# A change to a kernel

A Trainium2 kernel in raw Bass. Each change is traced through the code before it is run; then its result is given, and at the end why.

## The inputs

From the reference program:

~~~python
kernel_name = 'mk_gnn_ffn_d1_gnn_r32_b158f8'
~~~

The reference program's inputs, by name, type and shape:

~~~text
x: float32 [3125, 256]
src: int32 [50000]
dst: int32 [50000]
edge_weight: float32 [50000]
L0_gnn_w_nbr: float32 [256, 256]
L0_gnn_w_own: float32 [256, 256]
L0_gnn_bias: float32 [256]
L0_ffn_Wr: float32 [256, 8]
L0_ffn_br: float32 [8]
L0_ffn_ln_g: float32 [8, 256]
L0_ffn_ln_b: float32 [8, 256]
L0_ffn_W1: float32 [8, 256, 1024]
L0_ffn_b1: float32 [8, 1024]
L0_ffn_W2: float32 [8, 1024, 256]
L0_ffn_b2: float32 [8, 256]
~~~

## The kernel

This version passes the check below. Parts that the changes do not touch are left out, as marked.

~~~python
from contextlib import ExitStack
import concourse.bass as bass
from concourse import mybir
P = 128
F32 = mybir.dt.float32
I32 = mybir.dt.int32
BF16 = mybir.dt.bfloat16
ALU = mybir.AluOpType
ACT = mybir.ActivationFunctionType
AX = mybir.AxisListType
ds = bass.ds
CHUNKS_PER_GROUP = 7
LAG = 5
EPS = 1e-5
def gnn_moe(nc, x, src_t, dst_t, dst_first, wgt_t, w_nbr, w_own, bias, Wr, br, ln_g, ln_b, W1, b1, W2, b2, out):
    D = x.shape[1]
    NT = x.shape[0] // P
    N = 3125
    NROW = NT * P
    NCH = src_t.shape[1]
    CG = CHUNKS_PER_GROUP
    NG = NCH // CG
    NIT = NG // 2
    E = b1.shape[0]
# ... lines 25 to 30 stand in the diff
    TRASH = NROW
    assert NCH == 2 * NIT * CG and NT == TG * NTG and KD == 2 and MT % 4 == 0
    assert LAG + 2 < NIT < NT + LAG
    ctx = ExitStack()
    with ctx:
        def sb(name, cols, dt=F32, parts=P):
            return ctx.enter_context(nc.sbuf_tensor(name, [parts, cols], dt))
        def bank(name, n=1):
            return ctx.enter_context(nc.psum_tensor(name, [P, n, 512], F32))
        def sem(name):
# ... lines 41 to 48 stand in the diff
        def early(cols):
            cut[0] += cols
            assert cut[0] <= E * KH * D
            return w2_sb[:, cut[0] - cols:cut[0]]
        agg_t = early(KD * AW)
# ... lines 54 to 77 stand in the diff
        eps_sb = sb("eps_sb", 1)
        bias_sb = sb("bias_sb", D)
        br_sb = sb("br_sb", E)
        wr_sb = sb("wr_sb", KD * E)
        lng_sb, lnb_sb = sb("lng_sb", KD * E), sb("lnb_sb", KD * E)
        stat = sb("stat", 2 * TG * 6)
        mv = sb("mv", NT * 2)
# ... lines 85 to 93 stand in the diff
        slot_i = sb("slot_i", 2 * NT, I32)
        part_i = sb("part_i", 4 * NT, I32)
# ... lines 96 to 124 stand in the diff
        staged = [sem(f"staged{k}") for k in range(2)]
        s_ready, group_done, group_added = sem("s_ready"), sem("group_done"), sem("group_added")
        r_gathered = [sem(f"r_gathered{k}") for k in range(CG)]
        r_staged, r_s, r_done, r_added, r_shift = (
            sem("r_staged"), sem("r_s"), sem("r_done"), sem("r_added"), sem("r_shift"))
# ... lines 130 to 133 left out
        z_ready, stat2, var2, std2, rstd2, zn_scale, zn_ready, zn_out = (
            sem("z_ready"), sem("stat2"), sem("var2"), sem("std2"), sem("rstd2"), sem("zn_scale"), sem("zn_ready"),
            sem("zn_out"))
        z_tr, z_copied, logit_done, logit_added = (
            sem("z_tr"), sem("z_copied"), sem("logit_done"), sem("logit_added"))
        carried, pool_carried = sem("carried"), sem("pool_carried")
# ... lines 140 to 151 stand in the diff
        @block.sync
        def _(sp):
            for g in range(NTG):
# ... lines 155 to 158 left out
            sp.dma_start(wown_sb.rearrange("p (k n) -> p k n", k=KD),
                         w_own.rearrange("(k p) n -> p k n", p=P)).then_inc(small_in, 16)
            sp.dma_start(bias_sb[:, :], bias.rearrange("(a n) -> a n", a=1).to_broadcast([P, D])
                         ).then_inc(small_in, 16)
            sp.dma_start(br_sb[:, :], br.rearrange("(a n) -> a n", a=1).to_broadcast([P, E])
                         ).then_inc(small_in, 16)
# ... lines 165 to 193 stand in the diff
                        sp.wait_ge(group_done, 2 * i + half + 1)
                        stage(2 * i + 2 + half, half)
                if tile:
# ... lines 197 to 210 stand in the diff
            n = 0
            for t, v in ((ident, 0.0), (lower, 1.0), (ones, 1.0), (eps_sb, EPS)):
                pool.memset(t[:, :], v).then_inc(pool_step, 1)
# ... lines 214 to 226 left out
            pool.iota(node_id[:, :], [[P, NT]], base=1, channel_multiplier=1,
                      allow_small_or_imprecise_dtypes=True).then_inc(consts_ready, 1)
            pool.iota(trash_id[:, :], [[1, 1]], base=TRASH + 1, channel_multiplier=1,
                      allow_small_or_imprecise_dtypes=True).then_inc(consts_ready, 1)
            pool.iota(early_g[:, NG:2 * NG], [[P, NIT], [0, 2]], base=(1 - LAG) * P, channel_multiplier=0,
                      allow_small_or_imprecise_dtypes=True).then_inc(least_ready, 1)
# ... lines 233 to 239 stand in the diff
                with pool.Fori(0, NT) as w:
                    with pool.Fori(0, NG) as g:
                        pool.wait_ge(r_done, w * NG + g + 1)
                        pool.dma_start(r_stage[:, :], src_t[:, ds(g * CG, CG)]).then_inc(r_staged, 16)
# ... lines 244 to 261 left out
            def rows(a, k):
                if not (isinstance(a, int) and a < 4):
                    pool.wait_ge(m_tr, a - 3)
                pool.tensor_copy(gat_stage[:, k:k + 1], slot_idx[:, ds(a, 1)]).then_inc(m_staged, 1)
                pool.wait_ge(m_staged, a + 1)
                pool.sem_inc(pool_carried, 1)
                pool.indirect_dma_start(
# ... lines 269 to 275 stand in the diff
                if not (isinstance(a, int) and a == 0):
                    pool.wait_ge(m_sum, 16 * a)
# ... lines 278 to 297 stand in the diff
            def step(ins):
# ... lines 299 to 316 stand in the diff
            step(dve.tensor_reduce(n_bad[:, 1:2], early_g[:, 0:NG], AX.X, ALU.add))
            step(dve.tensor_tensor(n_bad[:, 0:1], n_bad[:, 0:1], n_bad[:, 1:2], ALU.add))
            dve.tensor_scalar(n_bad[:, 2:3], n_bad[:, 0:1], -1.0, float(NCH + NG), ALU.mult, ALU.add
                              ).then_inc(edge_tables, 1)
            dve.wait_ge(bad_summed, 1)
# ... lines 322 to 353 stand in the diff
                    s = half * CG + k
                    last = dve.tensor_scalar(S[:, s * P:(s + 1) * P], iota_f[:, :], table[:, ds(c0 + k, 1)],
                                             wgt_sb[:, ds(c0 + k, 1)], ALU.is_equal, ALU.mult)
                last.then_inc(done, 1)
# ... lines 358 to 361 left out
            with dve.If(bad):
                dve.sem_inc(r_added, 1)
                dve.sem_inc(r_shift, 1)
                with dve.Fori(0, NT) as w:
                    with dve.Fori(0, NG) as g:
                        dve.wait_ge(r_done, w * NG + g + 1)
                        dve.wait_ge(r_shift, w + 1)
                        one_hots(rest, g * CG, 0, r_s)
# ... lines 370 to 384 stand in the diff
                dve.wait_ge(nbr_done, t + 1)
                dve.tensor_tensor(at, at, ps_o[:, 0, 0:D], ALU.add).then_inc(half_sum, 1)
                dve.wait_ge(half_sum, t + 1)
                dve.tensor_tensor(at, at, bias_sb[:, :], ALU.add).then_inc(x1_ready, 1)
# ... lines 389 to 394 left out
            def z_of(t):
                dve.wait_ge(std1, t + 1)
                dve.reciprocal(rs2[:, 0:1], rs2[:, 0:1]).then_inc(rstd1, 1)
                dve.wait_ge(rstd1, t + 1)
# ... lines 399 to 409 stand in the diff
            def zn_scale_of(t):
                dve.wait_ge(std2, t + 1)
                dve.reciprocal(rs2[:, 1:2], rs2[:, 1:2]).then_inc(rstd2, 1)
# ... lines 413 to 419 left out
            def iteration(i, chunks, norm, tile):
                if norm:
                    own_norm_of(i - LAG)
                if tile:
                    x1_of(i - LAG - 1)
                if chunks:
                    if not (isinstance(i, int) and i == 0):
                        dve.wait_ge(group_done, 2 * i - 1)
                    one_hots(rel, i * (2 * CG), 0, s_ready)
                if tile:
                    z_of(i - LAG - 1)
                if chunks:
                    if not (isinstance(i, int) and i == 0):
                        dve.wait_ge(group_done, 2 * i)
                    one_hots(rel, i * (2 * CG) + CG, 1, s_ready)
                if tile:
                    zn_scale_of(i - LAG - 1)
                if chunks:
                    for half in range(2):
                        g = 2 * i + half
                        base = dve.value_load(first_sb[0:1, ds(g, 1)], min_val=0, max_val=NROW)
                        dve.wait_ge(group_done, g + 1)
                        if not (isinstance(g, int) and g == 0):
                            dve.wait_ge(group_added, g)
                        sums(base, half, group_added)
                if tile:
                    logits_of(i - LAG - 1)
# ... lines 447 to 494 left out
            cnt, start, tiles, upto, tbase, off = per_e
# ... lines 496 to 510 left out
            for k, mask in enumerate((m1, m2)):
# ... lines 512 to 514 left out
                at = slot_i[:, k * NT:(k + 1) * NT]
                dve.tensor_scalar(part_i[:, 2 * k * NT:(2 * k + 1) * NT], at, 7, None, ALU.arith_shift_right)
                step(dve.tensor_scalar(part_i[:, (2 * k + 1) * NT:(2 * k + 2) * NT], at, P - 1, None, ALU.bitwise_and))
            step(dve.tensor_copy(place[:, :], part_i[:, :]))
            step(dve.tensor_scalar(tile_e[:, :], iota_f[:, 0:MT], tbase[:, 1:2], None, ALU.is_ge))
# ... lines 520 to 547 stand in the diff
                    if n == 0 and not (isinstance(a, int) and a == 0):
# ... lines 549 to 584 stand in the diff
                act.wait_ge(group_added, 2 * t + 2 * LAG)
                act.activation(tile_t[:, 0:KD * P].rearrange("p (k n) -> p k n", k=KD),
                               agg_v[:, :, ds(t * P, P)], ACT.Copy).then_inc(agg_copied, 1)
                act.wait_ge(own_tr, t + 1)
                act.activation(tile_t[:, KD * P:2 * KD * P], ps_t[:, 0, 0:KD * P], ACT.Copy).then_inc(own_copied, 1)
            def iteration(i, norm, tile):
                t = i - LAG - 1
                if tile:
                    act.wait_ge(var1, t + 1)
                    act.activation(rs2[:, 0:1], mv2[:, 1:2], ACT.Sqrt, bias=eps_sb[:, :]).then_inc(std1, 1)
                if norm:
                    copies(i - LAG)
                if tile:
                    act.wait_ge(var2, t + 1)
                    act.activation(rs2[:, 1:2], mv2[:, 3:4], ACT.Sqrt, bias=eps_sb[:, :]).then_inc(std2, 1)
# ... lines 600 to 611 stand in the diff
                iteration(i, True, True)
            def last_copies(t):
# ... lines 614 to 626 left out
            def scaled(a, k):
                e = act.value_load(tile_ei[0:1, ds(a, 1)], min_val=0, max_val=E - 1)
                act.wait_ge(m_tr, a + 1)
                if not (isinstance(a, int) and a < 2):
                    act.wait_ge(m_h, 2 * a - 2)
                for d in range(KD):
                    last = act.activation(xe_t[:, (k * KD + d) * P:(k * KD + d + 1) * P],
                                          ps_t[:, 0, d * P:(d + 1) * P], ACT.Identity,
                                          bias=lnb_sb[:, ds(e + d * E, 1)], scale=lng_sb[:, ds(e + d * E, 1)])
# ... lines 636 to 654 stand in the diff
            pe.wait_ge(consts_ready, 7)
            pe.matmul(ps_l[:, 0, 0:1], ones[:, :], n_bad[:, 2:3], start=True, stop=True).then_inc(bad_summed, 1)
            pe.wait_ge(small_in, 7 * 16)
            def products(half, rows_in, count, ready, count_s, free, count_f, done):
                for k in range(CG):
# ... lines 660 to 665 left out
                    for d in range(KD):
                        last = pe.matmul(ps_agg[:, 2 * half + d, 0:P], G[:, s * D + d * P:s * D + (d + 1) * P],
# ... lines 668 to 678 left out
            def group(i, half):
                first = isinstance(i, int) and i == 0
                products(half, gathered, 16 * i + 16, s_ready, 2 * i + half + 1,
                         group_added, None if first else 2 * i + half - 1, group_done)
            def own_transpose(t):
# ... lines 684 to 686 left out
                for d in range(KD):
                    last = pe.transpose(ps_t[:, 0, d * P:(d + 1) * P], one_tile[:, d * P:(d + 1) * P], ident[:, :])
                last.then_inc(own_tr, 1)
            def node_product(t):
# ... lines 691 to 694 left out
                for j, w in ((0, wnbr_sb), (1, wown_sb)):
                    for d in range(KD):
                        last = pe.matmul(ps_o[:, 0, 0:D], tile_t[:, (j * KD + d) * P:(j * KD + d + 1) * P],
                                         w[:, d * D:(d + 1) * D], start=(j + d == 0), stop=(j + d == KD))
                last.then_inc(nbr_done, 1)
            def z_transpose(t):
# ... lines 701 to 703 left out
                for d in range(KD):
                    last = pe.transpose(ps_l[:, 0, d * P:(d + 1) * P], zt[:, d * P:(d + 1) * P], ident[:, :])
                last.then_inc(z_tr, 1)
            def logits_of(t):
# ... lines 708 to 710 left out
                for d in range(KD):
                    last = pe.matmul(ps_l[:, 1, 0:E], z_t[:, d * P:(d + 1) * P], wr_sb[:, d * E:(d + 1) * E],
                                     start=(d == 0), stop=(d == KD - 1))
                last.then_inc(logit_done, 1)
            def iteration(i, chunks, norm, tile):
                if norm:
                    own_transpose(i - LAG)
                if chunks:
                    group(i, 0)
                if norm:
                    node_product(i - LAG)
                if tile:
                    z_transpose(i - LAG - 1)
                if chunks:
                    group(i, 1)
                if tile:
                    logits_of(i - LAG - 1)
# ... lines 728 to 734 left out
            with pe.Fori(NIT, NT + LAG) as i:
                iteration(i, False, True, True)
            iteration(NT + LAG, False, False, True)
# ... lines 738 to 761 stand in the diff
                    pe.wait_ge(m_xt, a)
                for d in range(KD):
                    last = pe.transpose(ps_t[:, 0, d * P:(d + 1) * P], xe[:, k * D + d * P:k * D + (d + 1) * P],
                                        ident[:, :])
                last.then_inc(m_tr, 1)
            def layer1(a, k, e):
# ... lines 768 to 789 stand in the diff
                    pe.wait_ge(m_gelu, 2 * a + n + 1)
                    if not (isinstance(a, int) and a == 0):
                        pe.wait_ge(m_htc, 2 * a - 1 + n)
                    for j in range(4):
                        last = pe.transpose(ps_ht[:, n, j * P:(j + 1) * P],
# ... lines 795 to 797 left out
            def tile(a, k, rows_ahead):
                if rows_ahead is not None:
                    rows_t(a + 1, (k + 1) % 4, rows_ahead)
                layer1(a, k % 2, expert(a))
                if not (isinstance(a, int) and a == 0):
                    layer2(a - 1, expert(a - 1))
# ... lines 804 to 815 stand in the diff
    import concourse.bacc as bacc
    from concourse.bass_utils import run_bass_kernel_spmd
    n, d = x.shape
    rows = -(-n // P) * P
    per_it = 2 * CHUNKS_PER_GROUP * P
    edges = -(-len(src) // per_it) * per_it
    experts, _, hidden = L0_ffn_W1.shape
# ... lines 823 to 825 left out
    arrays = {
# ... lines 827 to 832 left out
        "Wr": np.ascontiguousarray(np.asarray(L0_ffn_Wr).reshape(-1, P, experts).transpose(1, 0, 2).reshape(P, -1)),
        "br": np.asarray(L0_ffn_br),
# ... lines 835 to 844 stand in the diff
    args = [nc.dram_tensor(k, v.shape, mybir.dt.from_np(v.dtype), kind="ExternalInput").ap()
            for k, v in arrays.items()]
# ... lines 847 to 850 left out
~~~

## The check

Each version is built for the chip and then run in the instruction-level simulator with its race detector on. The run must end, and the outputs must be finite and agree with the reference within bounds. A version can fail by a data race, a semaphore race, a deadlock, NaN or inf, wrong values, a read of memory that it has not written, or a refusal by the build. The simulator fills memory that was never written with NaN and refuses most reads of bytes that still belong to an earlier tile.

## Change 1, to the kernel above

~~~diff
--- before.py
+++ after.py
@@ -25,6 +25,7 @@
     H = b1.shape[1]
     KD, KH = D // P, H // P
     MT = (2 * N + E * (P - 1)) // P
+    SURE = 2 * N // P // 4 * 4
     TG = 5
     NTG = NT // TG
     AW = NROW + P
@@ -41,8 +42,6 @@
             return ctx.enter_context(nc.semaphore(name))
         xn_dram = nc.dram_tensor("xn_dram", [NROW, D], F32).ap()
         ex_dram = nc.dram_tensor("ex_dram", [NROW + P, D], F32).ap()
-        b1s_dram = nc.dram_tensor("b1s_dram", [3, E * H], BF16).ap()
-        b2s_dram = nc.dram_tensor("b2s_dram", [3, E * D], BF16).ap()
         w1_sb = sb("w1_sb", E * KD * H)
         w2_sb = sb("w2_sb", E * KH * D)
         cut = [0]
@@ -54,24 +53,31 @@
         agg_v = agg_t.rearrange("p (k n) -> p k n", k=KD)
         xs = early(NT * D)
         wnbr_sb, wown_sb = early(KD * D), early(KD * D)
-        xg_stage = early(TG * D)
-        b1s_sb = sb("b1s_sb", E * H, BF16, 3)
-        b2s_sb = sb("b2s_sb", E * D, BF16, 3)
+        b2_sb = sb("b2_sb", E * D)
+        b1_sb = sb("b1_sb", E * H)
+        cut_b = [0]
+        def early_b(cols):
+            cut_b[0] += cols
+            assert cut_b[0] <= E * H
+            return b1_sb[:, cut_b[0] - cols:cut_b[0]]
+        S = early_b(2 * CG * P)
+        wgt_sb = early_b(NCH)
+        rel = early_b(NCH)
+        rest = early_b(NCH)
+        inside = early_b(NCH)
+        one_tile = early_b(D)
+        tile_t = early_b(2 * KD * P)
+        zt, zn, z_t = early_b(D), early_b(D), early_b(KD * P)
+        xg_stage = [early_b(TG * D), early(TG * D)]
         G = sb("G", 2 * CG * D)
-        S = sb("S", 2 * CG * P)
         dst_sb = sb("dst_sb", NCH, I32)
         first_sb = sb("first_sb", NG, I32)
-        wgt_sb = sb("wgt_sb", NCH)
-        rel = sb("rel", NCH)
-        rest = sb("rest", NCH)
-        inside = sb("inside", NCH)
         early_g = sb("early_g", 2 * NG)
         idx_stage, r_stage = sb("idx_stage", 2 * CG, I32), sb("r_stage", CG, I32)
         n_bad = sb("n_bad", 3)
         good = sb("good", 1)
         bad_i = sb("bad_i", 1, I32)
         ident, iota_f, ones, lower = sb("ident", P), sb("iota_f", P), sb("ones", P), sb("lower", P)
-        ones3 = sb("ones3", P, BF16, 3)
         iota_e, iota_e8 = sb("iota_e", NT * E), sb("iota_e8", NT * E)
         node_id = sb("node_id", NT)
         trash_id = sb("trash_id", 1)
@@ -85,9 +91,6 @@
         rstd = sb("rstd", NT)
         mv2, rs2 = sb("mv2", 4), sb("rs2", 2)
         nmr = sb("nmr", 1)
-        one_tile = sb("one_tile", D)
-        tile_t = sb("tile_t", 2 * KD * P)
-        zt, zn, z_t = sb("zt", D), sb("zn", D), sb("z_t", KD * P)
         logit = sb("logit", NT * E)
         small = [sb(f"small{i}", NT * E) for i in range(7)]
         per = [sb(f"per{i}", NT) for i in range(10)]
@@ -96,29 +99,26 @@
         place = sb("place", 4 * NT)
         per_e = [sb(f"per_e{i}", E) for i in range(6)]
         cnt_i = sb("cnt_i", 2 * E, I32)
-        hot_row, hot_tile = sb("hot_row", 2 * P), sb("hot_tile", 2 * 2 * MT)
+        hot_row, hot_tile = G[:, 0:2 * TG * P], G[:, 2 * TG * P:2 * TG * P + 4 * TG * MT]
         tok = sb("tok", 2 * MT)
         slot_idx = sb("slot_idx", MT, I32)
         tile_e, tile_ei = sb("tile_e", MT), sb("tile_ei", MT, I32)
+        tile_used, last_tile = sb("tile_used", MT, I32), sb("last_tile", 1, I32)
         gat_stage, sca_stage = sb("gat_stage", 4, I32), sb("sca_stage", 2, I32)
         hid, hid_t, xe, xe_t = G[:, 0:H], G[:, H:2 * H], G[:, 2 * H:2 * H + 4 * D], G[:, 2 * H + 4 * D:2 * H + 6 * D]
-        y = sb("y", 2 * D)
-        bpart = sb("bpart", 2 * (E * H // P))
-        bsplit = sb("bsplit", 3 * (E * H // P), BF16)
-        b2part = sb("b2part", 2 * (E * D // P))
-        b2split = sb("b2split", 3 * (E * D // P), BF16)
+        y = sb("y", 3 * D)
         ps_agg = bank("ps_agg", 4)
         ps_t = bank("ps_t")
         ps_o = bank("ps_o")
         ps_l = bank("ps_l", 2)
         ps_h, ps_ht = ps_agg[:, 0:2, :], ps_agg[:, 2:4, :]
         x_in = [sem(f"x_in{g}") for g in range(NTG)]
-        edges_in, small_in, w1_in, w2_in = sem("edges_in"), sem("small_in"), sem("w1_in"), sem("w2_in")
-        parts_in, parts_out, parts_back = sem("parts_in"), sem("parts_out"), sem("parts_back")
-        consts_ready, ones3_ready = sem("consts_ready"), sem("ones3_ready")
+        edges_in, small_in = sem("edges_in"), sem("small_in")
+        w1_in, w2_in, b1_in, b2_in = sem("w1_in"), sem("w2_in"), sem("b1_in"), sem("b2_in")
+        consts_ready = sem("consts_ready")
         dve_step, pool_step = sem("dve_step"), sem("pool_step")
         var_ready, std_ready = sem("var_ready"), sem("std_ready")
-        xn_ready, xn_out = sem("xn_ready"), sem("xn_out")
+        xn_ready, xn_out = sem("xn_ready"), [sem("xn_out0"), sem("xn_out1")]
         least_ready = sem("least_ready")
         edge_tables, bad_summed, bad_ready = sem("edge_tables"), sem("bad_summed"), sem("bad_ready")
         gathered = [sem(f"gathered{k}") for k in range(2 * CG)]
@@ -140,12 +140,13 @@
         trash_zero, trash_out = sem("trash_zero"), sem("trash_out")
         shifted, exp_ready, masks_ready, ranks_ready = (
             sem("shifted"), sem("exp_ready"), sem("masks_ready"), sem("ranks_ready"))
-        hot_ready, hot_used, slots_ready = sem("hot_ready"), sem("hot_used"), sem("slots_ready")
+        hot_eq, hot_ids, hot_ready, hot_used, slots_ready = (
+            sem("hot_eq"), sem("hot_ids"), sem("hot_ready"), sem("hot_used"), sem("slots_ready"))
         m_staged, m_sstaged = sem("m_staged"), sem("m_sstaged")
         m_gath = [sem(f"m_gath{k}") for k in range(4)]
         m_tr, m_xt, m_h, m_gelu, m_ht, m_htc, m_y, m_yw = (
             sem("m_tr"), sem("m_xt"), sem("m_h"), sem("m_gelu"), sem("m_ht"), sem("m_htc"), sem("m_y"), sem("m_yw"))
-        m_sum = sem("m_sum")
+        m_sum, m_hb, m_yb = sem("m_sum"), sem("m_hb"), sem("m_yb")
         x_v = x.rearrange("(g t p) d -> g p t d", g=NTG, p=P)
         xn_v = xn_dram.rearrange("(g t p) d -> g p t d", g=NTG, p=P)
         block = ctx.enter_context(nc.Block())
@@ -165,29 +166,24 @@
             sp.dma_start(wr_sb[:, :], Wr).then_inc(small_in, 16)
             sp.dma_start(lng_sb[:, :], ln_g).then_inc(small_in, 16)
             sp.dma_start(lnb_sb[:, :], ln_b).then_inc(small_in, 16)
-            sp.dma_start(bpart[:, 0:E * H // P], b1.rearrange("e (q n) -> (e q) n", q=P // E)).then_inc(parts_in, 16)
-            sp.dma_start(b2part[:, 0:E * D // P], b2.rearrange("e (q n) -> (e q) n", q=P // E)).then_inc(parts_in, 16)
             for g in range(NTG):
                 sp.wait_ge(xn_ready, g + 1)
-                sp.dma_start(xn_v[g], xg_stage.rearrange("p (t d) -> p t d", t=TG)).then_inc(xn_out, 16)
+                sp.dma_start(xn_v[g], xg_stage[g % 2].rearrange("p (t d) -> p t d", t=TG)).then_inc(xn_out[g % 2], 16)
             def stage(g, half):
                 sp.dma_start(idx_stage[:, half * CG:(half + 1) * CG], src_t[:, ds(g * CG, CG)]
                              ).then_inc(staged[half], 16)
             stage(0, 0)
             stage(1, 1)
-            for e in range(E):
-                sp.dma_start(w1_sb[:, e * KD * H:(e + 1) * KD * H], W1[:, e, :]).then_inc(w1_in, 16)
+            sp.dma_start(b2_sb[:, :], b2.rearrange("(a e) n -> a (e n)", a=1).to_broadcast([P, E * D])
+                         ).then_inc(b2_in, 16)
             sp.wait_ge(trash_zero, 1)
             sp.dma_start(ex_dram[TRASH:TRASH + P, :], y[:, 0:D]).then_inc(trash_out, 16)
             sp.dma_start(out[TRASH:TRASH + P, :], y[:, 0:D]).then_inc(trash_out, 16)
-            sp.wait_ge(parts_out, 6 * 16)
-            sp.dma_start(b1s_sb[:, :], b1s_dram).then_inc(parts_back, 16)
-            sp.dma_start(b2s_sb[:, :], b2s_dram).then_inc(parts_back, 16)
             def store(t):
                 sp.wait_ge(x1_ready, t + 1)
                 sp.dma_start(out[ds(t * P, P), :], xs[:, ds(t * D, D)]).then_inc(x1_out, 16)
                 sp.wait_ge(zn_ready, t + 1)
-                sp.dma_start(ex_dram[ds(t * P, P), :], zn[:, :]).then_inc(zn_out, 16)
+                sp.dma_start(ex_dram[ds(t * P, P), :], zn).then_inc(zn_out, 16)
             def iteration(i, chunks, tile):
                 if chunks:
                     for half in range(2):
@@ -197,14 +193,26 @@
                     store(i - LAG - 1)
             with sp.Fori(0, LAG + 1) as i:
                 iteration(i, True, False)
-            with sp.Fori(LAG + 1, NIT - 1) as i:
+            with sp.Fori(LAG + 1, LAG + 1 + E * KD) as i:
+                iteration(i, True, True)
+                sp.dma_start(w1_sb[:, ds((i - LAG - 1) * H, H)], W1[:, ds((i - LAG - 1) * H, H)]).then_inc(w1_in, 16)
+            with sp.Fori(LAG + 1 + E * KD, NIT - 1) as i:
                 iteration(i, True, True)
             with sp.Fori(NIT - 1, NT + LAG + 1) as i:
                 iteration(i, False, True)
             sp.wait_ge(x1_out, 16 * NT)
+            sp.wait_ge(zn_out, 16 * NT)
             sp.wait_ge(nbr_done, NT)
-            for e in range(E):
-                sp.dma_start(w2_sb[:, e * KH * D:(e + 1) * KH * D], W2[:, e, :]).then_inc(w2_in, 16)
+            sp.wait_ge(logit_done, NT)
+            def weights_of(e):
+                if not (isinstance(e, int) and e == 0):
+                    sp.wait_ge(b1_in, 16 * e)
+                    sp.wait_ge(w2_in, 16 * e)
+                sp.dma_start(b1_sb[:, ds(e * H, H)], b1[ds(e, 1), :].to_broadcast([P, H])).then_inc(b1_in, 16)
+                sp.dma_start(w2_sb[:, ds(e * (KH * D), KH * D)], W2[:, ds(e * (KH * D), KH * D)]).then_inc(w2_in, 16)
+            weights_of(0)
+            with sp.Fori(1, E) as e:
+                weights_of(e)
             sp.wait_ge(trash_out, 32)
         @block.gpsimd
         def _(pool):
@@ -233,7 +241,8 @@
             def gather(to, at, done):
                 pool.indirect_dma_start(out=to, out_offset=None, in_=xn_dram,
                                         in_offset=bass.IndirectOffsetOnAxis(ap=at, axis=0)).then_inc(done, 16)
-            pool.wait_ge(xn_out, 16 * NTG)
+            pool.wait_ge(xn_out[0], 16 * ((NTG + 1) // 2))
+            pool.wait_ge(xn_out[1], 16 * (NTG // 2))
             pool.wait_ge(bad_ready, 1)
             bad = pool.value_load(bad_i[0:1, 0:1], min_val=0, max_val=1)
             with pool.If(bad):
@@ -269,7 +278,7 @@
                     out=xe[:, k * D:(k + 1) * D], out_offset=None, in_=ex_dram,
                     in_offset=bass.IndirectOffsetOnAxis(ap=gat_stage[:, k:k + 1], axis=0),
                 ).then_inc(m_gath[k], 16)
-            def add_rows(a, k):
+            def add_rows(a, k, b):
                 pool.tensor_copy(sca_stage[:, k:k + 1], slot_idx[:, ds(a, 1)]).then_inc(m_sstaged, 1)
                 pool.wait_ge(m_sstaged, a + 1)
                 pool.wait_ge(m_yw, a + 1)
@@ -278,20 +287,29 @@
                 pool.sem_inc(pool_carried, 1)
                 pool.indirect_dma_start(
                     out=out, out_offset=bass.IndirectOffsetOnAxis(ap=sca_stage[:, k:k + 1], axis=0),
-                    in_=y[:, k * D:(k + 1) * D], in_offset=None, compute_op=ALU.add,
+                    in_=y[:, b * D:(b + 1) * D], in_offset=None, compute_op=ALU.add,
                 ).then_inc(m_sum, 16)
+            def used(a):
+                return pool.value_load(tile_used[0:1, a:a + 1], min_val=0, max_val=1)
             for a in range(4):
                 rows(a, a)
             for a in range(4):
                 rows(a + 4, a)
-                add_rows(a, a % 2)
-            with pool.Fori(1, MT // 4 - 1) as i:
+                add_rows(a, a % 2, a % 2)
+            with pool.Fori(1, SURE // 4 - 1) as i:
                 for k in range(4):
                     rows(4 * i + (k + 4), k)
-                    add_rows(4 * i + k, k % 2)
-            for a in range(MT - 4, MT):
-                add_rows(a, a % 2)
-            pool.wait_ge(m_sum, 16 * MT)
+                    add_rows(4 * i + k, k % 2, k % 2)
+            for a in range(SURE - 4, MT):
+                if a + 4 < MT:
+                    with pool.If(used(a + 4)):
+                        rows(a + 4, a % 4)
+                if a < SURE:
+                    add_rows(a, a % 2, 2 if a == SURE - 1 else a % 2)
+                else:
+                    with pool.If(used(a)):
+                        add_rows(a, a % 2, 2)
+            pool.wait_ge(m_sum, 16 * pool.value_load(last_tile[0:1, 0:1], min_val=SURE, max_val=MT - 1) + 16)
         @block.vector
         def _(dve):
             steps = [0]
@@ -299,18 +317,16 @@
                 steps[0] += 1
                 ins.then_inc(dve_step, 1)
                 dve.wait_ge(dve_step, steps[0])
-            dve.memset(ones3[:, :], 1.0).then_inc(ones3_ready, 1)
-            step(dve.memset(agg_t, 0.0))
             dve.wait_ge(edges_in, 48)
-            step(dve.tensor_tensor(rel[:, :].rearrange("p (g k) -> p g k", k=CG),
+            step(dve.tensor_tensor(rel.rearrange("p (g k) -> p g k", k=CG),
                                    dst_sb[:, :].rearrange("p (g k) -> p g k", k=CG),
                                    first_sb[:, :].rearrange("p (g k) -> p g k", k=1).to_broadcast([P, NG, CG]),
                                    ALU.subtract))
-            dve.tensor_scalar(inside[:, :], rel[:, :], 0.0, None, ALU.is_ge)
-            step(dve.tensor_scalar(rest[:, :], rel[:, :], float(P), None, ALU.is_lt))
-            step(dve.tensor_tensor(inside[:, :], inside[:, :], rest[:, :], ALU.mult))
-            dve.tensor_copy(rest[:, :], dst_sb[:, :])
-            dve.tensor_reduce(n_bad[:, 0:1], inside[:, :], AX.X, ALU.add)
+            dve.tensor_scalar(inside, rel, 0.0, None, ALU.is_ge)
+            step(dve.tensor_scalar(rest, rel, float(P), None, ALU.is_lt))
+            step(dve.tensor_tensor(inside, inside, rest, ALU.mult))
+            dve.tensor_copy(rest, dst_sb[:, :])
+            dve.tensor_reduce(n_bad[:, 0:1], inside, AX.X, ALU.add)
             dve.wait_ge(consts_ready, 7)
             dve.wait_ge(least_ready, 1)
             step(dve.tensor_tensor(early_g[:, 0:NG], first_sb[:, :], early_g[:, NG:2 * NG], ALU.is_ge))
@@ -322,32 +338,32 @@
             dve.tensor_scalar(good[:, :], ps_l[:, 0, 0:1], 0.0, None, ALU.is_equal)
             step(dve.tensor_scalar(bad_i[:, :], ps_l[:, 0, 0:1], 1.0, None, ALU.min))
             dve.sem_inc(bad_ready, 1)
-            for g in range(NTG):
+            def row_stats(g):
                 dve.wait_ge(x_in[g], 16)
+                o = g % 2 * TG * 6
                 for t in range(TG):
-                    last = dve.bn_stats(stat[:, t * 6:t * 6 + 6], xs[:, (g * TG + t) * D:(g * TG + t + 1) * D])
+                    last = dve.bn_stats(stat[:, o + t * 6:o + t * 6 + 6],
+                                        xs[:, (g * TG + t) * D:(g * TG + t + 1) * D])
                 step(last)
                 for t in range(TG):
-                    last = dve.bn_aggr(mv[:, 2 * (g * TG + t):2 * (g * TG + t) + 2], stat[:, t * 6:t * 6 + 6])
+                    last = dve.bn_aggr(mv[:, 2 * (g * TG + t):2 * (g * TG + t) + 2], stat[:, o + t * 6:o + t * 6 + 6])
                 last.then_inc(var_ready, 1)
-                dve.wait_ge(var_ready, g + 1)
+            row_stats(0)
+            for g in range(NTG):
+                if g + 1 < NTG:
+                    if g:
+                        dve.wait_ge(var_ready, g)
+                    row_stats(g + 1)
                 dve.wait_ge(std_ready, g + 1)
                 step(dve.reciprocal(rstd[:, g * TG:(g + 1) * TG], rstd[:, g * TG:(g + 1) * TG]))
-                if g:
-                    dve.wait_ge(xn_out, 16 * g)
+                if g > 1:
+                    dve.wait_ge(xn_out[g % 2], 16 * (g // 2))
                 for t in range(TG):
                     c = g * TG + t
-                    last = dve.tensor_scalar(xg_stage[:, t * D:(t + 1) * D], xs[:, c * D:(c + 1) * D],
+                    last = dve.tensor_scalar(xg_stage[g % 2][:, t * D:(t + 1) * D], xs[:, c * D:(c + 1) * D],
                                              mv[:, 2 * c:2 * c + 1], rstd[:, c:c + 1], ALU.subtract, ALU.mult)
                 last.then_inc(xn_ready, 1)
-            dve.wait_ge(parts_in, 32)
-            for part, split, n in ((bpart, bsplit, E * H // P), (b2part, b2split, E * D // P)):
-                a, b = part[:, 0:n], part[:, n:2 * n]
-                step(dve.tensor_copy(split[:, 0:n], a))
-                step(dve.tensor_tensor(b, a, split[:, 0:n], ALU.subtract))
-                step(dve.tensor_copy(split[:, n:2 * n], b))
-                step(dve.tensor_tensor(a, b, split[:, n:2 * n], ALU.subtract))
-                dve.tensor_copy(split[:, 2 * n:3 * n], a).then_inc(parts_in, 1)
+            step(dve.memset(agg_t, 0.0))
             dve.wait_ge(small_in, 7 * 16)
             def one_hots(table, c0, half, done):
                 for k in range(CG):
@@ -370,15 +386,15 @@
                         dve.wait_ge(r_done, w * NG + g + 2)
                         dve.wait_ge(r_added, w * NG + g + 1)
                         sums(w * P, 0, r_added)
-                    dve.tensor_scalar(rest[:, :], rest[:, :], float(-P), None, ALU.add).then_inc(r_shift, 1)
+                    dve.tensor_scalar(rest, rest, float(-P), None, ALU.add).then_inc(r_shift, 1)
                 dve.wait_ge(r_added, NT * NG + 1)
-            dve.tensor_scalar(wgt_sb[:, :], wgt_sb[:, :], good[:, 0:1], None, ALU.mult)
+            dve.tensor_scalar(wgt_sb, wgt_sb, good[:, 0:1], None, ALU.mult)
             step(dve.tensor_scalar(first_sb[:, :], first_sb[:, :], float(-NROW), good[:, 0:1], ALU.add, ALU.mult))
             step(dve.tensor_scalar(first_sb[:, :], first_sb[:, :], float(NROW), None, ALU.add))
             def own_norm_of(t):
                 if not (isinstance(t, int) and t == 0):
                     dve.wait_ge(own_tr, t)
-                dve.tensor_scalar(one_tile[:, :], xs[:, ds(t * D, D)], mv[:, ds(2 * t, 1)], rstd[:, ds(t, 1)],
+                dve.tensor_scalar(one_tile, xs[:, ds(t * D, D)], mv[:, ds(2 * t, 1)], rstd[:, ds(t, 1)],
                                   ALU.subtract, ALU.mult).then_inc(own_norm, 1)
             def x1_of(t):
                 at = xs[:, ds(t * D, D)]
@@ -399,11 +415,11 @@
                 if not (isinstance(t, int) and t == 0):
                     dve.wait_ge(z_tr, t)
                     dve.wait_ge(zn_ready, t)
-                dve.tensor_scalar(zt[:, :], xs[:, ds(t * D, D)], mv2[:, 0:1], rs2[:, 0:1],
+                dve.tensor_scalar(zt, xs[:, ds(t * D, D)], mv2[:, 0:1], rs2[:, 0:1],
                                   ALU.subtract, ALU.mult).then_inc(z_ready, 1)
                 dve.wait_ge(z_ready, t + 1)
                 dve.sem_inc(carried, 1)
-                dve.bn_stats(stat[:, 6:12], zt[:, :]).then_inc(stat2, 1)
+                dve.bn_stats(stat[:, 6:12], zt).then_inc(stat2, 1)
                 dve.wait_ge(stat2, t + 1)
                 dve.sem_inc(carried, 1)
                 dve.bn_aggr(mv2[:, 2:4], stat[:, 6:12]).then_inc(var2, 1)
@@ -520,28 +536,48 @@
             for e in range(2, E):
                 step(dve.scalar_tensor_tensor(out=tile_e[:, :], in0=iota_f[:, 0:MT], scalar=tbase[:, e:e + 1],
                                               in1=tile_e[:, :], op0=ALU.is_ge, op1=ALU.add))
+            dve.tensor_scalar(tile_used[:, :], iota_f[:, 0:MT], upto[:, E - 1:E], None, ALU.is_lt)
+            dve.tensor_scalar(last_tile[:, :], upto[:, E - 1:E], -1.0, None, ALU.add)
             step(dve.tensor_copy(tile_ei[:, :], tile_e[:, :]))
-            def slots_of(t, first):
+            def per_tile(v, t0, n):
+                return v[:, ds(t0, TG)].rearrange("p (t a) -> p t a", a=1).to_broadcast([P, TG, n])
+            def iotas(n):
+                return iota_f[:, 0:n].rearrange("p (a n) -> p a n", a=1).to_broadcast([P, TG, n])
+            def slots_of(g, first):
                 for k, wv in enumerate((w1v, w2v)):
                     if not first:
-                        dve.wait_ge(hot_used, 2 * t + k - 1)
-                    o = k * 2 * MT
-                    dve.tensor_scalar(hot_row[:, k * P:(k + 1) * P], iota_f[:, :],
-                                      place[:, ds((2 * k + 1) * NT + t, 1)], None, ALU.is_equal)
-                    dve.tensor_scalar(hot_tile[:, o:o + MT], iota_f[:, 0:MT], place[:, ds(2 * k * NT + t, 1)],
-                                      tokv[:, ds(t, 1)], ALU.is_equal, ALU.mult)
-                    dve.tensor_scalar(hot_tile[:, o + MT:o + 2 * MT], iota_f[:, 0:MT],
-                                      place[:, ds(2 * k * NT + t, 1)], wv[:, ds(t, 1)], ALU.is_equal, ALU.mult
-                                      ).then_inc(hot_ready, 1)
+                        dve.wait_ge(hot_used, 2 * g + k - 1)
+                    rows3 = hot_row[:, k * TG * P:(k + 1) * TG * P].rearrange("p (t n) -> p t n", t=TG)
+                    both = hot_tile[:, 2 * k * TG * MT:2 * (k + 1) * TG * MT].rearrange(
+                        "p (t a n) -> p t a n", t=TG, a=2)
+                    ids3, wgt3 = both[:, :, 0, :], both[:, :, 1, :]
+                    dve.tensor_tensor(wgt3, iotas(MT), per_tile(place, g * TG + 2 * k * NT, MT), ALU.is_equal
+                                      ).then_inc(hot_eq, 1)
+                    dve.tensor_tensor(rows3, iotas(P), per_tile(place, g * TG + (2 * k + 1) * NT, P), ALU.is_equal)
+                    dve.wait_ge(hot_eq, 2 * g + k + 1)
+                    dve.tensor_tensor(ids3, wgt3, per_tile(tokv, g * TG, MT), ALU.mult).then_inc(hot_ids, 1)
+                    dve.wait_ge(hot_ids, 2 * g + k + 1)
+                    dve.tensor_tensor(wgt3, wgt3, per_tile(wv, g * TG, MT), ALU.mult).then_inc(hot_ready, 1)
             slots_of(0, True)
-            with dve.Fori(1, NT) as t:
-                slots_of(t, False)
-            dve.wait_ge(hot_used, 2 * NT)
+            with dve.Fori(1, NTG) as g:
+                slots_of(g, False)
+            dve.wait_ge(hot_used, 2 * NTG)
             step(dve.tensor_copy(tok[:, :], ps_o[:, 0, 0:2 * MT]))
             step(dve.tensor_scalar(tile_e[:, :], tok[:, 0:MT], 0.0, trash_id[:, :], ALU.is_equal, ALU.mult))
             step(dve.scalar_tensor_tensor(out=tile_e[:, :], in0=tile_e[:, :], scalar=-1.0, in1=tok[:, 0:MT],
                                           op0=ALU.add, op1=ALU.add))
             dve.tensor_copy(slot_idx[:, :], tile_e[:, :]).then_inc(slots_ready, 1)
+            def expert(a):
+                return dve.value_load(tile_ei[0:1, ds(a, 1)], min_val=0, max_val=E - 1)
+            def add_b1(a):
+                e = expert(a)
+                dve.wait_ge(b1_in, e * 16 + 16)
+                for n in range(2):
+                    dve.wait_ge(m_h, 2 * a + n + 1)
+                    if n == 0 and not (isinstance(a, int) and a == 0):
+                        dve.wait_ge(m_ht, 2 * a)
+                    dve.tensor_tensor(hid[:, n * 512:(n + 1) * 512], ps_h[:, n, :],
+                                      b1_sb[:, ds(e * H + n * 512, 512)], ALU.add).then_inc(m_hb, 1)
             def hidden_copy(a):
                 for n in range(2):
                     dve.wait_ge(m_ht, 2 * a + n + 1)
@@ -549,36 +585,46 @@
                         dve.wait_ge(m_y, a)
                     dve.tensor_copy(hid_t[:, n * 512:(n + 1) * 512], ps_ht[:, n, :]).then_inc(m_htc, 1)
             def weigh(a, k):
+                at = y[:, k * D:(k + 1) * D]
+                e = expert(a)
                 dve.wait_ge(m_y, a + 1)
                 if not (isinstance(a, int) and a < 2):
-                    dve.wait_ge(m_sum, 16 * a - 16)
-                dve.tensor_scalar(y[:, k * D:(k + 1) * D], ps_o[:, 0, 0:D], tok[:, ds(a + MT, 1)], None, ALU.mult
-                                  ).then_inc(m_yw, 1)
+                    dve.wait_ge(m_sum, 16 * a if k == 2 else 16 * a - 16)
+                dve.tensor_tensor(at, ps_o[:, 0, 0:D], b2_sb[:, ds(e * D, D)], ALU.add).then_inc(m_yb, 1)
+                dve.wait_ge(m_yb, a + 1)
+                dve.tensor_scalar(at, at, tok[:, ds(a + MT, 1)], None, ALU.mult).then_inc(m_yw, 1)
+            def used(a):
+                return dve.value_load(tile_used[0:1, a:a + 1], min_val=0, max_val=1)
             dve.wait_ge(trash_out, 32)
+            dve.wait_ge(b2_in, 16)
+            add_b1(0)
             hidden_copy(0)
+            add_b1(1)
             weigh(0, 0)
             hidden_copy(1)
-            weigh(1, 1)
-            with dve.Fori(1, MT // 2) as i:
+            with dve.Fori(1, SURE // 2) as i:
                 for k in range(2):
+                    add_b1(2 * i + k)
+                    weigh(2 * i + (k - 1), (k + 1) % 2)
                     hidden_copy(2 * i + k)
-                    weigh(2 * i + k, k)
+            for a in range(SURE, MT):
+                with dve.If(used(a)):
+                    add_b1(a)
+                    weigh(a - 1, 2)
+                    hidden_copy(a)
+            weigh(dve.value_load(last_tile[0:1, 0:1], min_val=SURE, max_val=MT - 1), 2)
         @block.scalar
         def _(act):
             act.dma_start(dst_sb[:, :], dst_t).then_inc(edges_in, 16)
-            act.dma_start(wgt_sb[:, :], wgt_t).then_inc(edges_in, 16)
+            act.dma_start(wgt_sb, wgt_t).then_inc(edges_in, 16)
             act.dma_start(first_sb[:, :], dst_first.to_broadcast([P, NG])).then_inc(edges_in, 16)
             act.wait_ge(consts_ready, 1)
+            act.activation(rs2[:, 0:1], eps_sb[:, :], ACT.Sqrt)
             for g in range(NTG):
                 act.wait_ge(var_ready, g + 1)
                 v = mv[:, 2 * g * TG:2 * (g + 1) * TG]
                 act.activation(rstd[:, g * TG:(g + 1) * TG], v[:, 1:2 * TG:2], ACT.Sqrt, bias=eps_sb[:, :]
                                ).then_inc(std_ready, 1)
-            act.wait_ge(parts_in, 34)
-            for split, dram, n in ((bsplit, b1s_dram, E * H // P), (b2split, b2s_dram, E * D // P)):
-                for j in range(3):
-                    act.dma_start(dram[j:j + 1, :].rearrange("a (p n) -> (a p) n", p=P),
-                                  split[:, j * n:(j + 1) * n]).then_inc(parts_out, 16)
             def copies(t):
                 if not (isinstance(t, int) and t == 0):
                     act.wait_ge(nbr_done, t)
@@ -600,12 +646,12 @@
                     act.wait_ge(zn_scale, t + 1)
                     if not (isinstance(t, int) and t == 0):
                         act.wait_ge(zn_out, 16 * t)
-                    act.activation(zn[:, :], zt[:, :], ACT.Identity, bias=nmr[:, 0:1], scale=rs2[:, 1:2]
+                    act.activation(zn, zt, ACT.Identity, bias=nmr[:, 0:1], scale=rs2[:, 1:2]
                                    ).then_inc(zn_ready, 1)
                     act.wait_ge(z_tr, t + 1)
                     if not (isinstance(t, int) and t == 0):
                         act.wait_ge(logit_done, t)
-                    act.activation(z_t[:, :], ps_l[:, 0, 0:KD * P], ACT.Copy).then_inc(z_copied, 1)
+                    act.activation(z_t, ps_l[:, 0, 0:KD * P], ACT.Copy).then_inc(z_copied, 1)
             iteration(LAG, True, False)
             iteration(LAG + 1, True, True)
             with act.Fori(LAG + 2, NIT) as i:
@@ -636,19 +682,24 @@
                 last.then_inc(m_xt, 1)
             def gelu(a):
                 for n in range(2):
-                    act.wait_ge(m_h, 2 * a + n + 1)
-                    if n == 0 and not (isinstance(a, int) and a == 0):
-                        act.wait_ge(m_ht, 2 * a)
-                    act.activation(hid[:, n * 512:(n + 1) * 512], ps_h[:, n, :], ACT.Gelu).then_inc(m_gelu, 1)
+                    act.wait_ge(m_hb, 2 * a + n + 1)
+                    half = hid[:, n * 512:(n + 1) * 512]
+                    act.activation(half, half, ACT.Gelu).then_inc(m_gelu, 1)
+            def used(a):
+                return act.value_load(tile_used[0:1, a:a + 1], min_val=0, max_val=1)
             scaled(0, 0)
             scaled(1, 1)
             gelu(0)
-            with act.Fori(1, MT // 2) as i:
+            with act.Fori(1, SURE // 2) as i:
                 scaled(2 * i, 0)
                 gelu(2 * i - 1)
                 scaled(2 * i + 1, 1)
                 gelu(2 * i)
-            gelu(MT - 1)
+            for a in range(SURE, MT):
+                with act.If(used(a)):
+                    scaled(a, a % 2)
+                    gelu(a - 1)
+            gelu(act.value_load(last_tile[0:1, 0:1], min_val=SURE, max_val=MT - 1))
         @block.tensor
         def _(pe):
             pe.wait_ge(edge_tables, 1)
@@ -738,24 +789,26 @@
             pe.wait_ge(masks_ready, 1)
             pe.matmul(ps_l[:, 0, 0:NT * E], lower[:, :], small[3][:, :], start=True, stop=True)
             pe.matmul(ps_l[:, 1, 0:NT * E], ones[:, :], small[3][:, :], start=True, stop=True).then_inc(ranks_ready, 1)
-            def slots_of(t, first, final):
+            def slots_of(g, first, final):
                 for k in range(2):
-                    pe.wait_ge(hot_ready, 2 * t + k + 1)
-                    pe.matmul(ps_o[:, 0, 0:2 * MT], hot_row[:, k * P:(k + 1) * P],
-                              hot_tile[:, k * 2 * MT:(k + 1) * 2 * MT], start=(first and k == 0),
-                              stop=(final and k == 1), skip_group_check=True).then_inc(hot_used, 1)
+                    pe.wait_ge(hot_ready, 2 * g + k + 1)
+                    for j in range(TG):
+                        c = k * TG + j
+                        last = pe.matmul(ps_o[:, 0, 0:2 * MT], hot_row[:, c * P:(c + 1) * P],
+                                         hot_tile[:, c * 2 * MT:(c + 1) * 2 * MT], start=(first and c == 0),
+                                         stop=(final and c == 2 * TG - 1), skip_group_check=True)
+                    last.then_inc(hot_used, 1)
             pe.wait_ge(half_sum, NT)
             slots_of(0, True, False)
-            with pe.Fori(1, NT - 1) as t:
-                slots_of(t, False, False)
-            slots_of(NT - 1, False, True)
+            with pe.Fori(1, NTG - 1) as g:
+                slots_of(g, False, False)
+            slots_of(NTG - 1, False, True)
             pe.wait_ge(slots_ready, 1)
-            pe.wait_ge(w1_in, 16 * E)
-            pe.wait_ge(w2_in, 16 * E)
-            pe.wait_ge(parts_back, 32)
-            pe.wait_ge(ones3_ready, 1)
+            pe.wait_ge(w1_in, 16 * E * KD)
             def expert(a):
                 return pe.value_load(tile_ei[0:1, ds(a, 1)], min_val=0, max_val=E - 1)
+            def used(a):
+                return pe.value_load(tile_used[0:1, a:a + 1], min_val=0, max_val=1)
             def rows_t(a, k, n):
                 pe.wait_ge(m_gath[k], n)
                 if not (isinstance(a, int) and a == 0):
@@ -768,22 +821,21 @@
                 pe.wait_ge(m_xt, a + 1)
                 for n in range(2):
                     if not (isinstance(a, int) and a == 0):
-                        pe.wait_ge(m_gelu, 2 * a - 1 + n)
-                    pe.matmul(ps_h[:, n, :], ones3[:, :], b1s_sb[:, ds(e * H + n * 512, 512)], start=True, stop=False)
+                        pe.wait_ge(m_hb, 2 * a - 1 + n)
                     for d in range(KD):
                         last = pe.matmul(ps_h[:, n, :], xe_t[:, (k * KD + d) * P:(k * KD + d + 1) * P],
                                          w1_sb[:, ds(e * (KD * H) + d * H + n * 512, 512)],
-                                         start=False, stop=(d == KD - 1))
+                                         start=(d == 0), stop=(d == KD - 1))
                     last.then_inc(m_h, 1)
             def layer2(a, e):
                 if not (isinstance(a, int) and a == 0):
-                    pe.wait_ge(m_yw, a)
-                pe.matmul(ps_o[:, 0, 0:D], ones3[:, :], b2s_sb[:, ds(e * D, D)], start=True, stop=False)
+                    pe.wait_ge(m_yb, a)
+                pe.wait_ge(w2_in, e * 16 + 16)
                 for j in range(KH):
                     if j % 4 == 0:
                         pe.wait_ge(m_htc, 2 * a + j // 4 + 1)
                     last = pe.matmul(ps_o[:, 0, 0:D], hid_t[:, j * P:(j + 1) * P],
-                                     w2_sb[:, ds(e * (KH * D) + j * D, D)], start=False, stop=(j == KH - 1))
+                                     w2_sb[:, ds(e * (KH * D) + j * D, D)], start=(j == 0), stop=(j == KH - 1))
                 last.then_inc(m_y, 1)
             def hidden_t(a):
                 for n in range(2):
@@ -804,12 +856,22 @@
                 hidden_t(a)
             for a in range(4):
                 tile(a, a, 32 if a == 3 else 16)
-            with pe.Fori(1, MT // 4 - 1) as i:
+            with pe.Fori(1, SURE // 4 - 1) as i:
                 for k in range(4):
                     tile(4 * i + k, k, 16 * i + (32 if k == 3 else 16))
-            for k in range(4):
-                tile(MT - 4 + k, k, None if k == 3 else 4 * MT)
-            layer2(MT - 1, expert(MT - 1))
+            for a in range(SURE - 4, SURE - 1):
+                tile(a, a % 4, 16 * ((a + 1) // 4) + 16)
+            for a in range(SURE - 1, MT):
+                if a + 1 < MT:
+                    with pe.If(used(a + 1)):
+                        rows_t(a + 1, (a + 1) % 4, 16 * ((a + 1) // 4) + 16)
+                if a < SURE:
+                    tile(a, a % 4, None)
+                else:
+                    with pe.If(used(a)):
+                        tile(a, a % 4, None)
+            last = pe.value_load(last_tile[0:1, 0:1], min_val=SURE, max_val=MT - 1)
+            layer2(last, expert(last))
 def kernel(x, src, dst, edge_weight, L0_gnn_w_nbr, L0_gnn_w_own, L0_gnn_bias, L0_ffn_Wr, L0_ffn_br, L0_ffn_ln_g,
            L0_ffn_ln_b, L0_ffn_W1, L0_ffn_b1, L0_ffn_W2, L0_ffn_b2):
     import numpy as np
@@ -835,10 +897,10 @@
         "ln_g": np.ascontiguousarray(np.asarray(L0_ffn_ln_g).reshape(experts, -1, P).transpose(2, 1, 0).reshape(P, -1)),
         "ln_b": np.ascontiguousarray(np.asarray(L0_ffn_ln_b).reshape(experts, -1, P).transpose(2, 1, 0).reshape(P, -1)),
         "W1": np.ascontiguousarray(np.asarray(L0_ffn_W1).reshape(experts, -1, P, hidden).transpose(2, 0, 1, 3)
-                                   .reshape(P, experts, -1)),
+                                   .reshape(P, -1)),
         "b1": np.asarray(L0_ffn_b1),
         "W2": np.ascontiguousarray(np.asarray(L0_ffn_W2).reshape(experts, -1, P, d).transpose(2, 0, 1, 3)
-                                   .reshape(P, experts, -1)),
+                                   .reshape(P, -1)),
         "b2": np.asarray(L0_ffn_b2),
     }
     nc = bacc.Bacc("TRN2", target_bir_lowering=False, num_devices=1)
~~~

### Trace

1. The diff, in order.
 - `SURE` is added. The bf16 bias splits and their DRAM scratch go. `b2_sb` and `b1_sb` arrive, and S, the edge tables, one_tile, tile_t, zt, zn, z_t and `xg_stage[0]` become slices of `b1_sb`.
 - hot_row and hot_tile move into `G`; tile_used and last_tile are new; y grows to three slots.
 - Semaphores: xn_out becomes a pair; b1_in, b2_in, hot_eq, hot_ids, m_hb and m_yb are new.
 - SP: W1 is loaded in 16 pieces inside the tile loop; b1 and W2 are loaded per expert at the end.
 - Pool, DVE, ACT, PE: the tail is guarded by `used(a)`. DVE adds the biases, statistics run one group ahead, slot products cover TG tiles, and ACT gets a dummy Sqrt.

2. Sizes. N=3125 gives NT=25, NTG=5, NROW=3200. H is two halves of 512, so KH=8; KD=2, D=256. `MT % 4 == 0` with E=8 gives MT=7266//128=56, and SURE=48. `early` uses 6656+6400+1024+1280=15360 of 16384 columns. With NIT=28, `early_b` uses 1792+4·392+256+512+768+1280=6176 of 8192, and NIT=29 adds only 56. The new `b1_sb` and `b2_sb` add 40 KiB. About 20 KiB of bias splits, 7 KiB of S, 6 KiB of tables and 6 KiB of node tiles leave, along with the hot and part buffers, so the total does not grow. The hot area is 1280+1120=2400 of G's 3584 columns.

3. Is a stage of normalised rows overwritten while its DMA reads it? At g=2 the wait is `xn_out[0]` ≥ 16 (store 0). At g=3 it is `xn_out[1]` ≥ 16 (store 1), and at g=4 `xn_out[0]` ≥ 32. Each awaited count equals everything issued on that semaphore so far, so no other increment can fill it. Pool waits for 48 and 32, which are three and two stores.

4. The removed `dve.wait_ge(var_ready, g + 1)` protected DVE's read of mv. `dve.wait_ge(std_ready, g + 1)` now covers it, because ACT raises std_ready only after var_ready g+1. For stat, `row_stats(2)` reuses half 0 after `var_ready` ≥ 1, and `row_stats(3)` reuses half 1 after 2. The agg_t memset moved later but stays in a `step` ahead of every `sums`.

5. The dummy `act.activation(rs2[:, 0:1], eps_sb[:, :], ACT.Sqrt)` follows the same consts_ready wait that already covered eps_sb as a bias. rs2 is next written by ACT itself, and the Trainium skill's PSUM page gives ScalarE a strict FIFO queue.

6. Does the b1 or W2 load hit live early data? SP first waits for x1_out, zn_out, nbr_done and logit_done, all complete. nbr_done covers S, one_tile, tile_t and the products' weights. logit_done covers z_t and the transposes of zt. zn_out covers ACT's reading of zt, the DMA's reading of zn, and the statistics that led to them. xg_stage was read before Pool's xn_out waits, which precede the gathers PE used. agg_t reaches PE through ACT's copies. All old readers are therefore ordered.

7. Per-expert counts: `weights_of(e)` waits for 16e on both semaphores before issuing, so one load per semaphore is in flight. The DMA page warns that two DMAs sharing a semaphore can satisfy a wait early; serial issue closes that here. DVE waits `e * 16 + 16`, PE likewise. W1's 16 loads overlap, but PE waits for all 256. Its column e·2H+d·H matches the flattened array. The W1 loop covers i=6..21, followed by (22, NIT-1). This needs NIT≥24; the 50000 edges, padded to a multiple of 2·7·128=1792, give NIT=28, which also suits LAG=5 and NIT<30.

8. Slot products. For g=0, k=0: wgt3 is formed and hot_eq becomes 1; rows3 is formed; ids3 is formed after hot_eq; wgt3 is rescaled in place only after hot_ids 1. PE waits hot_ready 1 and issues five matmuls. hot_tile column c·2MT holds ids then weights, as `both` lays them out. At g=1, k=0 DVE waits hot_used ≥ 1; at g=4, k=1 it waits 8. `start` is set only at c=0 of g=0, so one ps_o group accumulates over 50 matmuls. The operands are SBUF fp32 with two free dimensions, like the tensor_tensor already in use. G's old reads ended at the last group_done DVE awaited. G's next users come after slots_ready, which follows hot_used 10.

9. Tail range. 6250 assignments need at least 49 tiles and at most 56, so last_tile lies in 48..55, matching `min_val=SURE`. This takes upto as an inclusive running count; its lines are left out. tile_used and last_tile are written before the `step` on tile_ei, and slots_ready follows. The waits that covered tile_ei cover them too.

10. Expert pipeline, first trips. PE runs rows 0, rows 1, layer1(0), hidden_t(0). ACT runs scaled 0, scaled 1, gelu 0; DVE runs add_b1(0), so m_hb is 2 and gelu(0) goes. hidden_copy(0) gives m_htc 2. Tile 1: layer1(1) needs m_hb 1 and 2; layer2(0) then gives m_y 1. DVE's add_b1(1) needs m_ht 2; weigh(0) needs m_y 1. scaled(2) needs only rows 2, issued ahead of hidden_t(1), and then gelu(1) runs. At tile 2, layer2(1) needs hidden_copy(1) and m_yb 1, both earlier on DVE. Could add_b1(2) ahead of weigh(1) block? It needs layer1(2), which PE issues before layer2(1), so no cycle forms.

11. Buffers there: hid is rewritten after m_ht 2a, ps_h after m_hb, ps_o after m_yb a, and xe_t after m_h 2a-2. weigh's in-place multiply waits for m_yb a+1.

12. End trips. DVE's loop ends with add_b1(47), weigh(46,0), hidden_copy(47). Tile 48 does weigh(47,2); Pool matches with `add_rows(47, 1, 2)`. weigh(48,2) waits m_sum 768, which is sums 0..47, so slot 2 is free. Pool's loop ends at rows 47 and add_rows 43; the tail starts at a=44 with rows 48. PE's gather counts: row 45 needs 192 in slot 1, its twelfth gather; row 48 needs 208 in slot 0, its thirteenth. ACT ends at scaled 47 and gelu 46. Used tiles form a prefix, so all four engines skip the same ones. With last=48, PE finishes layer2(48), DVE weigh(48,2), ACT gelu(48), and Pool waits for 784.

13. Weighing. The riskiest access is overlaying b1_sb on live node-phase buffers; the `zn_out`, `nbr_done` and `logit_done` waits close it. The printed lines leave no race, cycle or wrong index. What remains open is the builder's limits on the many branches. The forecast is that the version passes.

Verdict before the run: it passes the check (chance of passing: 80 in 100).

### Result

The version passed the check.

## Why change 1 passed

A near version failed with a semaphore race:

~~~text
SemaphoreRace: DVE (I-1103) waits for semaphore $117 xn_out >= 16, which can be met by SP (I-65) (incremented it to 16) and also by SP (I-67) (incremented it to 32): on hardware the wait may pass after either.
~~~

From that version to this one:

~~~diff
--- before.py
+++ after.py
@@ -119,5 +119,5 @@
         dve_step, pool_step = sem("dve_step"), sem("pool_step")
         var_ready, std_ready = sem("var_ready"), sem("std_ready")
-        xn_ready, xn_out = sem("xn_ready"), sem("xn_out")
+        xn_ready, xn_out = sem("xn_ready"), [sem("xn_out0"), sem("xn_out1")]
         least_ready = sem("least_ready")
         edge_tables, bad_summed, bad_ready = sem("edge_tables"), sem("bad_summed"), sem("bad_ready")
@@ -169,5 +169,5 @@
             for g in range(NTG):
                 sp.wait_ge(xn_ready, g + 1)
-                sp.dma_start(xn_v[g], xg_stage[g % 2].rearrange("p (t d) -> p t d", t=TG)).then_inc(xn_out, 16)
+                sp.dma_start(xn_v[g], xg_stage[g % 2].rearrange("p (t d) -> p t d", t=TG)).then_inc(xn_out[g % 2], 16)
             def stage(g, half):
                 sp.dma_start(idx_stage[:, half * CG:(half + 1) * CG], src_t[:, ds(g * CG, CG)]
@@ -242,5 +242,6 @@
                 pool.indirect_dma_start(out=to, out_offset=None, in_=xn_dram,
                                         in_offset=bass.IndirectOffsetOnAxis(ap=at, axis=0)).then_inc(done, 16)
-            pool.wait_ge(xn_out, 16 * NTG)
+            pool.wait_ge(xn_out[0], 16 * ((NTG + 1) // 2))
+            pool.wait_ge(xn_out[1], 16 * (NTG // 2))
             pool.wait_ge(bad_ready, 1)
             bad = pool.value_load(bad_i[0:1, 0:1], min_val=0, max_val=1)
@@ -357,5 +358,5 @@
                 step(dve.reciprocal(rstd[:, g * TG:(g + 1) * TG], rstd[:, g * TG:(g + 1) * TG]))
                 if g > 1:
-                    dve.wait_ge(xn_out, 16 * (g - 1))
+                    dve.wait_ge(xn_out[g % 2], 16 * (g // 2))
                 for t in range(TG):
                     c = g * TG + t
~~~

With two stage buffers, DVE waits for store g−2 while store g−1 may still be in flight. In the near version all stores incremented one `xn_out`, and `dve.wait_ge(xn_out, 16 * (g - 1))` first ran at g=2 as `xn_out >= 16`. SP had been free to issue store 0 and store 1, so 16 could be met by either. The message names exactly that: SP I-65 (to 16) and I-67 (to 32).

The passing version gives each buffer its own semaphore: `.then_inc(xn_out[g % 2], 16)` with `dve.wait_ge(xn_out[g % 2], 16 * (g // 2))`. At g=2 only store 0 has been issued on `xn_out[0]`, since store 2 needs `xn_ready` 3, which DVE raises later. At g=3 `xn_out[1]` needs 16, at g=4 `xn_out[0]` needs 32; each is everything issued so far on that semaphore. Pool waits for 48 and 32, three and two stores.

The rule comes from the message (a wait must not be meetable by different increments). The DMA page agrees: two in-flight DMAs on one semaphore can fill each other's count, so one semaphore per in-flight slot. The kernel before the change had one buffer and waited `16 * g`, so only one store was in flight.

The trace in hindsight. Step 3 decided it, working out g=2, 3 and 4 and stating that each awaited count equals everything issued on that semaphore.

A false step: 10, "scaled(2) needs only rows 2". It also waits `act.wait_ge(m_h, 2 * a - 2)`, that is m_h ≥ 2, which layer1(0) supplies, so nothing breaks.

Step 9 rests on the left-out `upto` lines, as it says. Step 8's claim that G's next users follow slots_ready rests for Pool's gathers on left-out Pool lines. The pass shows that the builder's branch limits cause no fault for this build and input in the simulator; no run on a chip is shown.

To carry over. When a change double-buffers a DMA staging tile, check that each store that a wait for a slot's release does not count, if it increments the same semaphore, is ordered after that wait or after the stores it counts: two stores in flight on one semaphore, ordered in neither way, make the lower count ambiguous, while one semaphore per slot keeps it exact.
